# A change to a kernel

A Trainium2 kernel in Tile for eight cores. Each change is traced through the code before it is run; then its result is given, and at the end why.

## The inputs

From the reference program:

~~~python
kernel_name = 'mk_adj_ffn_d1_adj_256_03cdb2'
~~~

The reference program's inputs, by name, type and shape, before any split over the cores:

~~~text
x: bfloat16 [4096, 256]
adj: bfloat16 [4096, 4096]
L0_gnn_W: bfloat16 [256, 256]
L0_gnn_a: bfloat16 [512, 1]
L0_gnn_w_ih: bfloat16 [768, 256]
L0_gnn_w_hh: bfloat16 [768, 256]
L0_gnn_b_ih: bfloat16 [768]
L0_gnn_b_hh: bfloat16 [768]
L0_ffn_gate_w: bfloat16 [256, 16]
L0_ffn_gate_b: bfloat16 [16]
L0_ffn_w1: bfloat16 [16, 256, 512]
L0_ffn_w2: bfloat16 [16, 256, 512]
L0_ffn_w3: bfloat16 [16, 512, 256]
~~~

## The kernel

This version passes the check below. Parts that the changes do not touch are left out, as marked.

~~~python
from contextlib import ExitStack
import concourse.tile as tile
import concourse.bass as bass
from concourse.libnrt import PhysicalAddress, get_dma_mask_from_physical, logical_to_physical_core_id
from concourse import mybir
from concourse import dve_ops
from concourse.masks import make_identity
BF = mybir.dt.bfloat16
F16 = mybir.dt.float16
F32 = mybir.dt.float32
I32 = mybir.dt.int32
U32 = mybir.dt.uint32
ALU = mybir.AluOpType
AF = mybir.ActivationFunctionType
ET = mybir.EngineType
AX = mybir.AxisListType
SH = ("core_a", "core_b", "hbm")
GROUPS = [list(range(8))]
SYNC = mybir.DependencyInfo(mybir.DependencyClass.Sync, mybir.DependencyReason.DATA)
class Plan:
    def __init__(self, start, gap):
        self.ops, self.last_w, self.readers, self.t0, self.gap = [], {}, {}, start, gap
    def add(self, eng, dur, fn, r=(), w=(), at=0.0, bias=0.0):
        i = len(self.ops)
        deps = set()
        for k in r:
            if k in self.last_w:
                deps.add(self.last_w[k])
        for k in w:
            if k in self.last_w:
                deps.add(self.last_w[k])
            deps.update(self.readers.get(k, ()))
        for k in r:
            self.readers.setdefault(k, []).append(i)
        for k in w:
            self.last_w[k] = i
            self.readers[k] = []
        deps.discard(i)
        self.ops.append((eng, dur, fn, sorted(deps), at, bias))
    def issue(self):
        n = len(self.ops)
        rank = [0.0] * n
        for i in range(n - 1, -1, -1):
            eng, dur, fn, deps, at, bias = self.ops[i]
            rank[i] = max(rank[i] + dur, bias)
            for d in deps:
# ... lines 47 to 50 left out
        while left:
            best = None
            for i in left:
                eng, dur, fn, deps, at, bias = self.ops[i]
                if any(done[d] is None for d in deps):
                    continue
                ready = max([self.t0, at] + [done[d] + self.gap for d in deps])
                b = max(ready, free.get(eng, self.t0))
                key = (b, -rank[i], i)
# ... lines 60 to 67 left out
def input_shard_spec():
    return {"x": (SH, None), "adj": (SH, None)}
def kernel(tc, ins, outs):
    nc = tc.nc
    V, A, PE, GP, SP = nc.vector, nc.scalar, nc.tensor, nc.gpsimd, nc.sync
    T4 = range(4)
    def spool(name):
        return tc.sbuf_pool(name=name, bufs=1, reuse_waits="tile")
    chain = []
    def big_dma(out, in_, depth, after=None):
        i = SP.dma_start(out=out, in_=in_)
        if after is not None:
            tc.add_manual_dep(i.ins, after.ins.name, SYNC, reason="behind the exchange")
        if len(chain) >= depth:
            tc.add_manual_dep(i.ins, chain[-depth].ins.name, SYNC, reason="bounded queue")
        chain.append(i)
        return i
    with ExitStack() as top:
        P = top.enter_context(spool("P"))
        psum = top.enter_context(tc.psum_pool(name="ps", bufs=1))
        bk = [psum.tile([128, 512], F32, name="bk%d" % i) for i in range(8)]
        def bb(i):
            return bk[i][:].bitcast(BF)
        xt = P.tile([128, 4, 256], BF, name="xt")
        SP.dma_start(out=xt[:, :, 0:256], in_=ins["x"].rearrange("(t p) d -> p t d", p=128))
        Wt = P.tile([128, 2, 256], BF, name="Wt")
        A.dma_start(out=Wt[:], in_=ins["L0_gnn_W"].rearrange("(k p) f -> p k f", p=128))
        ar = P.tile([4, 128], BF, name="ar")
        SP.dma_start(out=ar[:], in_=ins["L0_gnn_a"].rearrange("(c p) o -> c (p o)", p=128))
        zc = P.tile([128, 1], F32, name="zc")
        V.memset(zc[:], 0.0)
        wrm = P.tile([128, 1], F32, name="wrm")
        A.activation(out=wrm[:], in_=zc[:], func=AF.Exp)
        idb = P.tile([128, 128], BF, name="idb")
        make_identity(nc, idb[:])
        onesb = P.tile([128, 128], BF, name="onesb")
        V.memset(onesb[:], 1.0)
        onesf = P.tile([128, 128], F32, name="onesf")
        V.memset(onesf[:], 1.0)
        mhalf = P.tile([128, 4], F32, name="mhalf")
        V.memset(mhalf[:], -0.5)
        idf = P.tile([128, 128], F32, name="idf")
        V.tensor_copy(idf[:], idb[:])
        tri = P.tile([128, 128], BF, name="tri")
        u16 = P.tile([16, 4, 16], F32, name="u16")
        iota = P.tile([128, 1024], F16, name="iota")
        iot4 = P.tile([128, 4, 16], F32, name="iot4")
        Crz = P.tile([7, 512], BF, name="Crz")
        Cn = P.tile([7, 256], BF, name="Cn")
        Bn = P.tile([2, 256], BF, name="Bn")
        GP.affine_select(out=tri[:], in_=onesb[:], pattern=[[1, 128]], compare_op=ALU.is_gt, fill=0.0, base=0, channel_multiplier=-1)
        GP.affine_select(out=u16[:], in_=onesf[0:16, 0:64].rearrange("p (t e) -> p t e", t=4), pattern=[[0, 4], [1, 16]], compare_op=ALU.is_gt, fill=0.0, base=0, channel_multiplier=-1)
        GP.iota(iota[:], pattern=[[1, 1024]], base=0, channel_multiplier=0, allow_small_or_imprecise_dtypes=True)
        GP.iota(iot4[:], pattern=[[0, 4], [1, 16]], base=0, channel_multiplier=0, allow_small_or_imprecise_dtypes=True)
        e7 = P.tile([128, 7], BF, name="e7")
        V.memset(e7[:], 0.0)
        V.memset(e7[:, 2:5], 1.0)
        selA = P.tile([1, 7], BF, name="selA")
        selB = P.tile([1, 7], BF, name="selB")
        V.memset(selA[:], 0.0)
        V.memset(selA[:, 0:2], 1.0)
        V.memset(selB[:], 0.0)
        V.memset(selB[:, 5:7], 1.0)
        bih = P.tile([1, 768], BF, name="bih")
        bhh = P.tile([1, 768], BF, name="bhh")
        beta = P.tile([7, 1], F32, name="beta")
        V.tensor_scalar(out=beta[:], in0=idf[0:7, 3:4], scalar1=-2.0, scalar2=1.0, op0=ALU.mult, op1=ALU.add)
        xTb = P.tile([128, 2, 512], BF, name="xTb")
        r7 = P.tile([7, 512], BF, name="r7")
        mv = P.tile([128, 4, 2], F32, name="mv")
        std = P.tile([128, 4], F32, name="std")
        rstd = P.tile([128, 4], F32, name="rstd")
        hrs = P.tile([128, 4], F32, name="hrs")
        h32 = P.tile([128, 4, 256], F32, name="h32")
        wcT = P.tile([128, 2, 768], BF, name="wcT")
        whhT = P.tile([128, 2, 768], BF, name="whhT")
        ghn = P.tile([128, 4, 256], F32, name="ghn")
        x1 = P.tile([128, 4, 256], F32, name="x1")
        hp = P.tile([128, 4, 256], BF, name="hp")
        gwf = P.tile([128, 2, 16], F32, name="gwf")
        gbf = P.tile([128, 16], F32, name="gbf")
        cgf = P.tile([128, 16], F32, name="cgf")
        gb = P.tile([128, 16], BF, name="gb")
        gw = P.tile([128, 2, 16], BF, name="gw")
        t8 = P.tile([128, 4, 8], F32, name="t8")
        i8 = P.tile([128, 4, 8], U32, name="i8")
        xnb = P.tile([128, 4, 256], BF, name="xnb")
        NE1 = 9
        wts = {}
        fl = P.tile([1, 2], F32, name="fl")
        fli = P.tile([1, 1], I32, name="fli")
        flo = P.tile([1, 8], F32, name="flo")
        fla = P.tile([1, 8, 8], F32, name="fla")
        def load_expert(pool, e):
            a1 = pool.tile([128, 2, 512], BF, name="w1_%d" % e)
            a2 = pool.tile([128, 2, 512], BF, name="w2_%d" % e)
            a3 = pool.tile([128, 4, 256], BF, name="w3_%d" % e)
            big_dma(a1[:], ins["L0_ffn_w1"][e].rearrange("(k p) h -> p k h", p=128), 4)
            big_dma(a2[:], ins["L0_ffn_w2"][e].rearrange("(k p) h -> p k h", p=128), 4)
            big_dma(a3[:], ins["L0_ffn_w3"][e].rearrange("(k p) o -> p k o", p=128), 4)
            wts[e] = (a1, a2, a3)
        ALLM = {ET.PE, ET.Activation, ET.DVE, ET.Pool, ET.SP}
        with spool("Aa") as S, tc.manual_schedule(engines=ALLM):
            dall = P.tile([32, 512], F32, name="dall")
            xall = P.tile([128, 8, 4, 260], BF, name="xall")
            dl = S.tile([4, 512], F32, name="dl")
            wih = S.tile([128, 6, 256], BF, name="wih")
            whh = S.tile([128, 6, 256], BF, name="whh")
            wihT = S.tile([128, 2, 768], BF, name="wihT")
            adjp = {}
            def load_adj(c, after=None):
                adjp[c] = S.tile([128, 4, 512], BF, name="adjp", tag="adjp", bufs=5)
                return big_dma(adjp[c][:], ins["adj"].rearrange("(t p) j -> p t j", p=128)[:, :, c * 512:(c + 1) * 512], 2, after)
            SP.dma_start(out=bhh[:], in_=ins["L0_gnn_b_hh"].rearrange("(o f) -> o f", o=1))
            SP.dma_start(out=bih[:], in_=ins["L0_gnn_b_ih"].rearrange("(o f) -> o f", o=1))
            big_dma(whh[:], ins["L0_gnn_w_hh"].rearrange("(c p) d -> p c d", p=128), 2)
            coll = tc.collective(replica_groups=GROUPS, shared_outs=[dall[:], xall[:]], sems=3)
# ... lines 185 to 187 left out
            def fill(n, b=7):
                for _ in range(n):
                    PE.matmul(bk[b][:, 0:128], lhsT=onesb[:], rhs=onesb[:], start=True, stop=True)
            for q in range(8):
                PE.matmul(bk[6 + q // 4][:, (q % 4) * 128:(q % 4 + 1) * 128], lhsT=onesb[:], rhs=onesb[:], start=True, stop=True)
            fill(10)
            for k in range(2):
# ... lines 195 to 200 left out
            st = S.tile([128, 4, 6], F32, name="st")
# ... lines 202 to 205 left out
            ve = S.tile([128, 4], F32, name="ve")
            V.tensor_scalar(out=ve[:], in0=mv[:, :, 1], scalar1=1e-5, scalar2=None, op0=ALU.add)
            GP.tensor_tensor(out=rstd[:], in0=ve[:], in1=mhalf[:], op=ALU.pow)
            WT = S.tile([128, 2, 2, 128], BF, name="WT")
            acol = S.tile([128, 4], BF, name="acol")
# ... lines 211 to 219 left out
            M7 = S.tile([128, 4, 7], BF, name="M7")
            nm = S.tile([128, 4, 1], F32, name="nm")
            V.tensor_scalar(out=nm[:], in0=mv[:, :, 0:1], scalar1=-1.0, scalar2=None, op0=ALU.mult)
            V.tensor_copy(M7[:, :, 2:4], nm[:].broadcast_to([128, 4, 2]))
            wax = S.tile([128, 2, 4], BF, name="wax")
            pwv = psm[:, 0:4].rearrange("p (k o) -> p k o", k=2)
            V.tensor_copy(wax[:, :, 0:2], pwv)
            V.tensor_tensor(out=wax[:, :, 2:4], in0=pwv, in1=wax[:, :, 0:2], op=ALU.subtract)
            V.tensor_tensor(out=M7[:, :, 4:5], in0=nm[:], in1=M7[:, :, 2:3], op=ALU.subtract)
            V.tensor_tensor(out=std[:], in0=ve[:], in1=rstd[:], op=ALU.mult)
            stdv = std[:].rearrange("p (t o) -> p t o", o=1)
            V.tensor_copy(M7[:, :, 0:1], stdv)
            V.tensor_tensor(out=M7[:, :, 1:2], in0=stdv, in1=M7[:, :, 0:1], op=ALU.subtract)
            GP.tensor_copy(M7[:, :, 5:7], M7[:, :, 0:2])
            for k in range(2):
                for c in range(6):
                    PE.transpose(bb(4 + k)[:, c * 128:(c + 1) * 128], whh[:, c, k * 128:(k + 1) * 128], idb[:])
            for q, col in enumerate((rstd[:], std[:], nm[:, :, 0])):
                PE.transpose(bk[1][0:4, (q + 1) * 128:(q + 2) * 128], col, idf[:])
            A.activation(out=dl[:, 128:512], in_=bk[1][0:4, 128:512], func=AF.Copy)
            for k in range(2):
                A.activation(out=whhT[:, k, :], in_=bb(4 + k)[:, 0:768], func=AF.Copy)
            q4 = [(kd, h) for kd in range(2) for h in range(2)]
            for (kd, h) in q4:
                PE.matmul(psm[:, 16:18], lhsT=onesb[:], rhs=wax[:, kd, 2 * h:2 * h + 2], start=(kd + h == 0), stop=(kd + h == 2))
            for t in T4:
                for (kd, h) in q4:
                    PE.matmul(psm[:, 32 + t * 2:34 + t * 2], lhsT=xTb[:, kd, t * 128:(t + 1) * 128], rhs=wax[:, kd, 2 * h:2 * h + 2], start=(kd + h == 0), stop=(kd + h == 2))
            mc = S.tile([128, 4, 2], F32, name="mc")
            V.tensor_tensor(out=mc[:], in0=mv[:, :, 0:1].broadcast_to([128, 4, 2]), in1=psm[:, 16:18].rearrange("p (t o) -> p t o", t=1).broadcast_to([128, 4, 2]), op=ALU.mult)
            sd = P.tile([128, 4, 2], F32, name="sd")
            V.tensor_tensor(out=mc[:], in0=psm[:, 32:40].rearrange("p (t o) -> p t o", t=4), in1=mc[:], op=ALU.subtract)
            rstv = rstd[:].rearrange("p (t o) -> p t o", o=1)
            V.tensor_tensor(out=sd[:], in0=mc[:], in1=rstv.broadcast_to([128, 4, 2]), op=ALU.mult)
            crt = {}
            def corr_a(ps_ap, n):
                crt[n] = S.tile([7, n], BF, name="crt%d" % n)
                A.activation(out=crt[n][:], in_=ps_ap, func=AF.Copy, scale=beta[:])
            def corr_v(ps_ap, n, dst):
                V.scalar_tensor_tensor(out=dst, in0=ps_ap, scalar=idf[0:7, 3:4], in1=crt[n][:], op0=ALU.mult, op1=ALU.add)
            PE.transpose(bk[1][0:4, 0:128], sd[:, :, 1], idf[:])
            ready = V.tensor_copy(dl[:, 0:128], bk[1][0:4, 0:128])
            inc = cc.remote_dma_broadcast_einops(dall[:], dl[:], remote_sem=dsem, repeat="R p f -> S (R p) f")
            load_adj(0, after=ready)
            V.tensor_scalar(out=hrs[:], in0=rstd[:], scalar1=0.5, scalar2=None, op0=ALU.mult)
            dgs = S.tile([128, 4, 128], F32, name="dgs")
            for t in T4:
                V.tensor_scalar(out=dgs[:, t, :], in0=idf[:], scalar1=sd[:, t, 0:1], scalar2=None, op0=ALU.mult)
            masks = {}
            turn2 = [0]
            def tbank():
                turn2[0] += 1
                return bb(4 + turn2[0] % 2)
            def mask_t(g):
                c = g // 2
                masks[g] = pt = tbank()
                for jj in range(2):
                    for ti in T4:
                        lo = ((g % 2) * 2 + jj) * 128
                        PE.transpose(pt[:, jj * 512 + ti * 128: jj * 512 + ti * 128 + 128], adjp[c][:, ti, lo:lo + 128], idb[:])
            def mask_e(g):
                mk = S.tile([128, 1024], BF, name="mk%d" % g)
                A.activation(out=mk[:], in_=masks[g], func=AF.Sign)
                masks[g] = mk
            wtb = {}
            def weight_t(src, k):
                wtb[k] = pt = tbank()
                for c in range(6):
                    PE.transpose(pt[:, c * 128:(c + 1) * 128], src[:, c, k * 128:(k + 1) * 128], idb[:])
            def weight_e(dst, k):
                A.activation(out=dst[:, k, :], in_=wtb[k][:, 0:768], func=AF.Copy)
            for t in T4:
                PE.transpose(bb(3)[0:7, 512 + t * 128: 512 + (t + 1) * 128], M7[:, t, :], idb[:])
            held = V.tensor_copy(r7[:], bb(3)[0:7, 512:1024])
            incy = cc.remote_dma_broadcast_einops(xall[:, :, 3, 0:256], xt[:, 3, :], remote_sem=wsem2, repeat="R p d -> S p R d")
            tc.add_manual_dep(cc.last_trigger.ins, held.ins.name, SYNC, reason="behind the scores")
            cc.wait_inc(dsem, inc, acquire=[dall[:]], expected_ns=2500)
            cc.wait_inc(wsem, incx, acquire=[xall[:, :, 0:3]], expected_ns=4000)
            cc.wait_inc(wsem2, incy, acquire=[xall[:, :, 3]], expected_ns=5000)
            coll.__exit__(None, None, None)
            load_adj(1)
            load_adj(2)
            def corr_mm():
                for (bq, lo, n) in ((bk[2], 0, 512), (bk[3], 512, 256)):
                    for k in range(2):
                        PE.matmul(bq[0:7, 0:n], lhsT=e7[:], rhs=whhT[:, k, lo:lo + n], start=(k == 0), stop=False)
                    if n == 512:
                        PE.matmul(bq[0:7, 0:n], lhsT=selA[:], rhs=bih[:, lo:lo + n], start=False, stop=False)
                    PE.matmul(bq[0:7, 0:n], lhsT=selB[:], rhs=bhh[:, lo:lo + n], start=False, stop=True)
            def hidden_n(t):
                tok = slice(t * 128, (t + 1) * 128)
                pg = bk[2 + t // 2][:, (t % 2) * 256:(t % 2) * 256 + 256]
                for k in range(2):
                    PE.matmul(pg, lhsT=xTb[:, k, tok], rhs=whhT[:, k, 512:768], start=(k == 0), stop=False)
                PE.matmul(pg, lhsT=r7[:, tok], rhs=Cn[:], start=False, stop=True)
            def hidden_e(t):
                pg = bk[2 + t // 2][:, (t % 2) * 256:(t % 2) * 256 + 256]
                A.activation(out=ghn[:, t, :], in_=pg, func=AF.Copy, scale=hrs[:, t:t + 1])
            corr_mm()
            PE.matmul(bk[0][:], lhsT=onesf[:], rhs=dgs[:].rearrange("p t i -> p (t i)"), start=True, stop=True)
            corr_a(bk[3][0:7, 0:256], 256)
            corr_v(bk[3][0:7, 0:256], 256, Cn[:])
            corr_a(bk[2][0:7, 0:512], 512)
            mx = S.tile([32, 2], F32, name="mx")
            dg = S.tile([32, 64], F32, name="dg")
            D = P.tile([128, 2], F32, name="D")
            V.tensor_reduce(out=mx[:, 0:1], in_=dall[:, 0:128], axis=AX.X, op=ALU.max)
            V.tensor_scalar(out=dg[:, 0:32], in0=idf[0:32, 0:32], scalar1=mx[:, 0:1], scalar2=None, op0=ALU.mult)
            pmx = bk[1]
            PE.matmul(pmx[:, 0:32], lhsT=onesf[0:32, :], rhs=dg[:, 0:32], start=True, stop=True)
            for q in range(4):
                PE.transpose(pmx[:, 64 + q * 32:96 + q * 32], dall[:, q * 128:(q + 1) * 128], idf[0:32, 0:32])
            V.tensor_reduce(out=D[:, 0:1], in_=pmx[:, 0:32], axis=AX.X, op=ALU.max)
            for t in (2, 3):
                hidden_n(t)
            mask_t(0)
            rl = S.tile([128, 512], F32, name="rl")
            nD = S.tile([128, 1], F32, name="nD")
            V.tensor_scalar(out=nD[:], in0=D[:, 0:1], scalar1=-0.8, scalar2=None, op0=ALU.mult)
            dd = S.tile([128, 32], F32, name="dd")
            V.tensor_scalar(out=dd[:], in0=pmx[:, 64:96], scalar1=D[:, 0:1], scalar2=None, op0=ALU.subtract)
            jc = S.tile([128, 2, 32], F32, name="jc")
            V.tensor_copy(jc[:].rearrange("p a j -> p (a j)"), pmx[:, 128:192])
            Rb = S.tile([128, 512], BF, name="Rb")
            Gj = S.tile([128, 32], F32, name="Gj")
            Aj = S.tile([128, 32], F32, name="Aj")
            A.activation(out=rl[:], in_=bk[0][:], func=AF.Exp, scale=-0.8, bias=nD[:])
            A.activation(out=Gj[:], in_=dd[:], func=AF.Exp, scale=0.2)
            A.activation(out=Aj[:], in_=dd[:], func=AF.Exp)
            mask_e(0)
            for t in (2, 3):
                hidden_e(t)
            V.tensor_scalar(out=Rb[:], in0=rl[:], scalar1=1.0, scalar2=None, op0=ALU.min)
            xcol = xall[:].rearrange("p r t f -> p (r t) f")
            for q in range(2):
                jq = jc[:, q, :].rearrange("p (j o) -> p j o", o=1)
                GP.tensor_copy(xcol[:, :, 256 + 2 * q:257 + 2 * q], jq)
                GP.tensor_tensor(out=xcol[:, :, 257 + 2 * q:258 + 2 * q], in0=jq, in1=xcol[:, :, 256 + 2 * q:257 + 2 * q], op=ALU.subtract)
            V.tensor_tensor(out=Gj[:], in0=Gj[:], in1=pmx[:, 96:128], op=ALU.mult)
            V.tensor_tensor(out=Aj[:], in0=Aj[:], in1=pmx[:, 96:128], op=ALU.mult)
            load_adj(3)
            load_adj(4)
            big_dma(wih[:], ins["L0_gnn_w_ih"].rearrange("(c p) d -> p c d", p=128), 2)
            SP.dma_start(out=Bn[:], in_=ins["L0_gnn_b_ih"].rearrange("(o f) -> (o f)", o=1)[512:768].partition_broadcast(2))
            SP.dma_start(out=gb[:], in_=ins["L0_ffn_gate_b"].rearrange("(o f) -> (o f)", o=1).partition_broadcast(128))
            SP.dma_start(out=gw[:], in_=ins["L0_ffn_gate_w"].rearrange("(k p) e -> p k e", p=128))
            plan = Plan(20.7, 0.15)
            for c in (5, 6, 7):
                plan.add("SP", 0.1, lambda c=c: load_adj(c), r=("adj%d" % (c - 5),), w=("adj%d" % c,))
            Tt = {}
            def ts(g, jj):
                if jj == 0:
                    Tt[g] = S.tile([128, 1024], BF, name="T", tag="T", bufs=5)
                jt = 2 * g + jj
                V.tensor_scalar(out=Tt[g][:, jj * 512:(jj + 1) * 512], in0=Rb[:], scalar1=Gj[:, jt:jt + 1], scalar2=Aj[:, jt:jt + 1], op0=ALU.mult, op1=ALU.max)
            def on_pool(g):
                return g in (2, 5, 8, 11, 14)
            def tt(g):
                (GP if on_pool(g) else V).tensor_tensor(out=masks[g][:], in0=Tt[g][:], in1=masks[g][:], op=ALU.mult)
            acc = [bk[0], bk[1], bk[6], bk[7]]
            prz = [bk[2], bk[3], bk[4], bk[5]]
            seen = [0] * 4
            def attend(g, ti):
                for jj in range(2):
                    jt = 2 * g + jj
                    PE.matmul(acc[ti][:, 0:260], lhsT=masks[g][:, jj * 512 + ti * 128: jj * 512 + (ti + 1) * 128], rhs=xall[:, jt // 4, jt % 4, :], start=(seen[ti] == 0), stop=(seen[ti] == 31))
                    seen[ti] += 1
            def hidden_rz(t):
                tok = slice(t * 128, (t + 1) * 128)
                for k in range(2):
                    PE.matmul(prz[t][:], lhsT=xTb[:, k, tok], rhs=whhT[:, k, 0:512], start=(k == 0), stop=False)
                PE.matmul(prz[t][:], lhsT=r7[:, tok], rhs=Crz[:], start=False, stop=False)
            def fold(kd):
                for kf in range(2):
                    PE.matmul(bk[2][:], lhsT=WT[:, kf, kd, :], rhs=wihT[:, kf, 0:512], start=(kf == 0), stop=(kf == 1))
                for kf in range(2):
                    PE.matmul(bk[3][:, 0:256], lhsT=WT[:, kf, kd, :], rhs=wihT[:, kf, 512:768], start=(kf == 0), stop=(kf == 1))
            def fold_e(kd):
                A.activation(out=wcT[:, kd, 0:512], in_=bk[2][:], func=AF.Copy)
                A.activation(out=wcT[:, kd, 512:768], in_=bk[3][:, 0:256], func=AF.Copy)
            def h_rows(t):
                GP.tensor_scalar(out=h32[:, t, :], in0=xt[:, t, 0:256], scalar1=mv[:, t, 0:1], scalar2=rstd[:, t:t + 1], op0=ALU.subtract, op1=ALU.mult)
            def gate_weights():
                for k in range(2):
                    PE.matmul(bk[3][:, 496:512], lhsT=onesb[:], rhs=gw[:, k, :], start=(k == 0), stop=(k == 1))
            def gate_centre():
                V.tensor_copy(cgf[:], bk[3][:, 496:512])
                V.scalar_tensor_tensor(out=gwf[:], in0=cgf[:].rearrange("p (o e) -> p o e", o=1).broadcast_to([128, 2, 16]), scalar=-1.0 / 256, in1=gw[:], op0=ALU.mult, op1=ALU.add)
            add = plan.add
            tk = [0]
            def bank():
                tk[0] += 1
                return "tb%d" % (tk[0] % 2)
            arrive = {0: 0, 1: 22.9, 2: 24.5, 3: 26.0, 4: 27.5, 5: 30.0, 6: 31.5, 7: 33.0}
            side = []
            def side_jobs(i):
                if i in (2, 3):
                    t = i - 2
                    add("PE", 0.4, lambda: hidden_n(t), w=("b2",))
                    add("ACT", 0.36, lambda: hidden_e(t), r=("b2",), w=("ghn%d" % t,))
                if i in (4, 5, 6, 7):
                    t = i - 4
                    add("Pool", 1.2, lambda: h_rows(t), w=("h%d" % t,), at=38.0 + 2 * t)
                if i in (8, 9):
                    k, key = i - 8, bank()
                    add("PE", 0.42, lambda: weight_t(wih, k), w=(key,), at=31.0)
                    add("ACT", 0.7, lambda: weight_e(wihT, k), r=(key,), w=("wihT%d" % k,))
                if i in (10, 11):
                    kd = i - 10
                    add("PE", 0.8, lambda: fold(kd), r=("wihT0", "wihT1"), w=("b2", "b3"))
                    add("ACT", 0.85, lambda: fold_e(kd), r=("b2", "b3"), w=("wc",))
                if i == 12:
                    add("PE", 0.05, gate_weights, w=("b3",))
                    add("DVE", 0.25, gate_centre, r=("b3",), w=("gwf",))
                    add("Pool", 0.14, lambda: GP.tensor_copy(gbf[:], gb[:]), w=("gbf",), at=38.0)
            def spread():
                V.tensor_reduce(out=mx[:, 1:2], in_=dall[:, 0:128], axis=AX.X, op=ALU.min)
                V.tensor_scalar(out=dg[:, 32:64], in0=idf[0:32, 0:32], scalar1=mx[:, 1:2], scalar2=None, op0=ALU.mult)
            def spread_b():
                PE.matmul(bk[3][:, 448:480], lhsT=onesf[0:32, :], rhs=dg[:, 32:64], start=True, stop=True)
            def spread_c():
                V.tensor_reduce(out=D[:, 1:2], in_=bk[3][:, 448:480], axis=AX.X, op=ALU.min)
                V.tensor_scalar(out=fl[:, 0:1], in0=D[0:1, 1:2], scalar1=D[0:1, 0:1], scalar2=-60.0, op0=ALU.subtract, op1=ALU.is_lt)
            add("DVE", 0.4, spread, w=("sp",), at=41.0)
            add("PE", 0.3, spread_b, r=("sp",), w=("b3",), at=41.0)
            add("DVE", 0.2, spread_c, r=("b3",), w=("fl",), at=41.0)
            add("DVE", 0.65, lambda: corr_v(bk[2][0:7, 0:512], 512, Crz[:]), w=("Crz", "b2"), at=23.5)
            for g in range(16):
                if g >= 1:
                    key = bank()
                    add("PE", 0.54, lambda g=g: mask_t(g), r=("adj%d" % (g // 2),), w=(key,), at=arrive[g // 2])
                    add("ACT", 0.9, lambda g=g: mask_e(g), r=(key,), w=("mk%d" % g,))
                for jj in range(2):
                    add("DVE", 0.33, lambda g=g, jj=jj: ts(g, jj), w=("T%d" % (g % 5),), at=21.3)
                add("Pool" if on_pool(g) else "DVE", 2.07 if on_pool(g) else 0.6, lambda g=g: tt(g), r=("T%d" % (g % 5),), w=("mk%d" % g,))
                for ti in T4:
                    add("PE", 0.27, lambda g=g, ti=ti: attend(g, ti), r=("mk%d" % g, "at%d" % ti), bias=30.0 + 8.0 * (3 - ti))
                side_jobs(g)
            def many(shape, dt, nm):
                return [S.tile(shape, dt, name="%s%d" % (nm, t)) for t in T4]
            rden = S.tile([128, 4], F32, name="rden")
            red = S.tile([128, 4, 2], F32, name="red")
            hpT = many([128, 2, 128], BF, "hpT")
            def quarter(nm):
                w = S.tile([128, 4, 512], BF, name=nm, tag="adjp", bufs=5)[:].rearrange("p a b -> p (a b)").bitcast(F32)
                return w
            wa_, wb_ = quarter("thA"), quarter("thB")
            th = [w[:, i * 512:(i + 1) * 512] for w in (wa_, wb_) for i in range(2)]
            q1, nn, xs = [[w[:, i * 256:(i + 1) * 256] for i in T4] for w in (quarter("q1"), quarter("nn"), quarter("xs"))]
            def gru_sum(t):
                V.tensor_reduce(out=red[:, t, :], in_=acc[t][:, 256:260].rearrange("p (a b) -> p a b", b=2), axis=AX.X, op=ALU.add)
                V.reciprocal(rden[:, t:t + 1], red[:, t, 0:1])
                V.tensor_scalar(out=rden[:, t:t + 1], in0=rden[:, t:t + 1], scalar1=std[:, t:t + 1], scalar2=None, op0=ALU.mult)
                V.tensor_scalar(out=red[:, t, 1:2], in0=red[:, t, 1:2], scalar1=rden[:, t:t + 1], scalar2=None, op0=ALU.mult)
            def gru_hp(t):
                A.activation(out=hp[:, t, :], in_=acc[t][:, 0:256], func=AF.Identity, scale=rden[:, t:t + 1], bias=red[:, t, 1:2])
            def tpv(t):
                return acc[t][:, 264:392].bitcast(BF)
            def gru_t(t):
                for k in range(2):
                    PE.transpose(tpv(t)[:, k * 128:(k + 1) * 128], hp[:, t, k * 128:(k + 1) * 128], idb[:])
            def gru_te(t):
                if t % 2:
                    A.activation(out=hpT[t][:].rearrange("p k i -> p (k i)"), in_=tpv(t), func=AF.Copy)
                else:
                    V.tensor_copy(hpT[t][:].rearrange("p k i -> p (k i)"), tpv(t))
            def gru_a(t):
                for k in range(2):
                    PE.matmul(prz[t][:], lhsT=hpT[t][:, k, :], rhs=wcT[:, k, 0:512], start=False, stop=(k == 1))
            def gru_a2(t):
                PE.matmul(acc[t][:, 0:256], lhsT=r7[0:2, t * 128:(t + 1) * 128], rhs=Bn[:], start=True, stop=False)
                for k in range(2):
                    PE.matmul(acc[t][:, 0:256], lhsT=hpT[t][:, k, :], rhs=wcT[:, k, 512:768], start=False, stop=(k == 1))
            def gru_th(t):
                A.activation(out=th[t], in_=prz[t][:], func=AF.Tanh, scale=hrs[:, t:t + 1])
            def gru_b1(t):
                V.scalar_tensor_tensor(out=q1[t], in0=th[t][:, 0:256], scalar=1.0, in1=ghn[:, t, :], op0=ALU.add, op1=ALU.mult)
            def gru_b2(t):
                V.scalar_tensor_tensor(out=q1[t], in0=acc[t][:, 0:256], scalar=rstd[:, t:t + 1], in1=q1[t], op0=ALU.mult, op1=ALU.add)
            def gru_n(t):
                A.activation(out=nn[t], in_=q1[t], func=AF.Tanh)
            def gru_z1(t):
                V.scalar_tensor_tensor(out=xs[t], in0=th[t][:, 256:512], scalar=1.0, in1=h32[:, t, :], op0=ALU.add, op1=ALU.mult)
            def gru_z2(t):
                V.scalar_tensor_tensor(out=xs[t], in0=xs[t], scalar=0.5, in1=xt[:, t, :], op0=ALU.mult, op1=ALU.add)
            def gru_z3(t):
                GP.tensor_scalar(out=th[t][:, 256:512], in0=th[t][:, 256:512], scalar1=-0.5, scalar2=0.5, op0=ALU.mult, op1=ALU.add)
            def gru_c1(t):
                V.tensor_tensor(out=q1[t], in0=th[t][:, 256:512], in1=nn[t], op=ALU.mult)
            def gru_c2(t):
                V.tensor_tensor(out=x1[:, t, :], in0=q1[t], in1=xs[t], op=ALU.add)
            lg = S.tile([128, 4, 16], F32, name="lg")
            st2 = S.tile([128, 4, 6], F32, name="st2")
            mv2 = S.tile([128, 4, 2], F32, name="mv2")
            nmr = S.tile([128, 4], F32, name="nmr")
            ve2 = S.tile([128, 4], F32, name="ve2")
            rs2 = S.tile([128, 4], F32, name="rs2")
            x1T = [th[t][:, 0:256].rearrange("p (k i) -> p k i", k=2) for t in T4]
            def gate_t(t):
                for k in range(2):
                    PE.transpose(prz[t][:, k * 128:(k + 1) * 128], x1[:, t, k * 128:(k + 1) * 128], idf[:])
            def gate_te(t):
                A.activation(out=th[t][:, 0:256], in_=prz[t][:, 0:256], func=AF.Copy)
            def gate_st(t):
                V.bn_stats(out=st2[:, t, :], in_=x1[:, t, :])
                V.bn_aggr(out=mv2[:, t, :], in_=st2[:, t, :])
                V.tensor_scalar(out=ve2[:, t:t + 1], in0=mv2[:, t, 1:2], scalar1=1e-5, scalar2=None, op0=ALU.add)
            def gate_rs(t):
                GP.tensor_tensor(out=rs2[:, t:t + 1], in0=ve2[:, t:t + 1], in1=mhalf[:, 0:1], op=ALU.pow)
            def gate_mm(t):
                for k in range(2):
                    PE.matmul(prz[t][:, 256:272], lhsT=x1T[t][:, k, :], rhs=gwf[:, k, :], start=(k == 0), stop=(k == 1))
            def gate_pick(t):
                V.scalar_tensor_tensor(out=lg[:, t, :], in0=prz[t][:, 256:272], scalar=rs2[:, t:t + 1], in1=gbf[:], op0=ALU.mult, op1=ALU.add)
                V.max(t8[:, t, :], lg[:, t, :])
                V.max_index(i8[:, t, :], t8[:, t, :], lg[:, t, :])
            def normed_b(t):
                GP.tensor_scalar(out=nmr[:, t:t + 1], in0=mv2[:, t, 0:1], scalar1=rs2[:, t:t + 1], scalar2=-1.0, op0=ALU.mult, op1=ALU.mult)
            def normed(t):
                A.activation(out=xnb[:, t, :], in_=x1[:, t, :], func=AF.Identity, scale=rs2[:, t:t + 1], bias=nmr[:, t:t + 1])
            przk = ["b2", "b3", "tb0", "tb1"]
            for t in T4:
                def K(nm, t=t):
                    return "%s.%d" % (nm, t)
                def op(eng, dur, fn, r="", w="", t=t, K=K):
                    add(eng, dur, lambda: fn(t), r=tuple(K(k) for k in r.split()), w=tuple(K(k) for k in w.split()), bias=34.0 + 8.0 * (3 - t))
                add("PE", 0.81, lambda t=t: hidden_rz(t), r=("Crz",), w=(przk[t], K("prz")), bias=34.0 + 8.0 * (3 - t))
                add("DVE", 0.65, lambda t=t: gru_sum(t), w=("at%d" % t, K("sum")), bias=34.0 + 8.0 * (3 - t))
                op("ACT", 0.45, gru_hp, "sum", "hp")
                op("PE", 0.14, gru_t, "hp", "tp")
                op("DVE" if t % 2 == 0 else "ACT", 0.26, gru_te, "tp", "hpT")
                add("PE", 0.53, lambda t=t: gru_a(t), r=(K("hpT"), "wc"), w=(K("prz"),), bias=34.0 + 8.0 * (3 - t))
                add("PE", 0.4, lambda t=t: gru_a2(t), r=(K("hpT"), "wc"), w=(K("an"), K("hp")), bias=34.0 + 8.0 * (3 - t))
                op("ACT", 0.57, gru_th, "prz", "th thz")
                add("DVE", 0.33, lambda t=t: gru_b1(t), r=(K("th"), "ghn%d" % t), w=(K("q"),), bias=34.0 + 8.0 * (3 - t))
                op("DVE", 0.4, gru_b2, "an", "q")
                op("ACT", 0.31, gru_n, "q", "n")
                add("DVE", 0.33, lambda t=t: gru_z1(t), r=(K("thz"), "h%d" % t), w=(K("xs"),), bias=34.0 + 8.0 * (3 - t))
                op("Pool", 0.37, gru_z3, "", "thz")
                op("DVE", 0.33, gru_z2, "", "xs")
                op("DVE", 0.33, gru_c1, "thz n", "q")
                op("DVE", 0.33, gru_c2, "q xs", "x1")
                op("PE", 0.27, gate_t, "x1", "prz")
                op("ACT", 0.27, gate_te, "prz", "th")
                op("DVE", 0.55, gate_st, "x1", "ve")
                op("Pool", 0.5, gate_rs, "ve", "rs")
                add("PE", 0.25, lambda t=t: gate_mm(t), r=(K("th"), "gwf"), w=(K("prz"),), bias=34.0 + 8.0 * (3 - t))
                add("DVE", 0.4, lambda t=t: gate_pick(t), r=(K("prz"), K("rs"), "gbf"), w=(K("i8"),), bias=34.0 + 8.0 * (3 - t))
                op("Pool", 0.24, normed_b, "rs ve", "nmr")
                op("ACT", 0.49, normed, "rs nmr x1", "xnb")
            def idle():
                for _ in range(3):
                    PE.matmul(bk[0][:, 392:512], lhsT=onesb[:], rhs=onesb[:, 0:120], start=True, stop=True)
            for i in range(22):
                add("PE", 0.3, idle, r=("sum.3",), w=("idle",), at=58.0 + 0.55 * i)
            plan.issue()
            for e in range(NE1):
# ... lines 577 to 580 left out
        e12 = S2.tile([128, 4, 2], F32, name="e12")
        oh1 = S2.tile([128, 4, 16], BF, name="oh1")
        oh2 = S2.tile([128, 4, 16], BF, name="oh2")
        oh = S2.tile([128, 4, 16], BF, name="oh")
        cT = S2.tile([16, 128], F32, name="cT")
        pm = S2.tile([128, 2, 4, 16], F32, name="pm")
        pos = S2.tile([128, 2, 4], F32, name="pos")
        ci = P.tile([1, 32], I32, name="ci")
        xg = S2.tile([128, 2, 1536], BF, name="xg")
        yT = S2.tile([128, 2, 1536], BF, name="yT")
        Gs = S2.tile([128, 8, 512], BF, name="Gs")
        Sd = S2.tile([128, 4, 2, 1024], BF, name="Sd")
        dgg = S2.tile([128, 4, 2, 128], BF, name="dgg")
        gd = S2.tile([128, 4], F32, name="gd")
        gt = S2.tile([128, 4], F32, name="gt")
        g12 = S2.tile([128, 2, 4], F32, name="g12")
        def route(Ss):
# ... lines 598 to 605 left out
            if Ss is not None:
                fill(14)
            PE.matmul(pr[:, 0:64], lhsT=tri[:], rhs=oh[:].rearrange("p t e -> p (t e)"), start=True, stop=False)
            for t in range(1, 4):
                for t2 in range(t):
                    PE.matmul(pr[:, t * 16:(t + 1) * 16], lhsT=onesb[:], rhs=oh[:, t2, :], start=False, stop=False)
            PE.matmul(pr[:, 0:64], lhsT=cT[:], rhs=u16[:].rearrange("p t e -> p (t e)"), start=False, stop=True)
            PE.matmul(po[0:1, 0:16], lhsT=cT[:, 0:1], rhs=idf[0:16, 0:16], start=True, stop=True)
            PE.matmul(po[0:1, 16:32], lhsT=cT[:, 0:1], rhs=u16[:, 0, :], start=True, stop=True)
            if Ss is not None:
                fill(12)
# ... lines 617 to 642 left out
            for c in range(2):
                for d in range(2):
                    if d == 0:
                        A.activation(out=xg[:, d, c * 512:(c + 1) * 512], in_=pxg[c * 2 + d][:], func=AF.Copy)
                    else:
                        V.tensor_copy(xg[:, d, c * 512:(c + 1) * 512], pxg[c * 2 + d][:])
            V.tensor_scalar(out=g12[:, 0, :], in0=gt[:], scalar1=0.5, scalar2=0.5, op0=ALU.mult, op1=ALU.add)
# ... lines 650 to 653 left out
        with tc.sbuf_pool(name="B1", bufs=1, reuse_waits="tile") as S3, tc.manual_schedule(engines={ET.PE}):
            Ss = S3.tile([128, 4, 1024], BF, name="Ss")
# ... lines 656 to 663 left out
        S = top.enter_context(spool("B2"))
        cn, of = [], []
        def load_sizes(q):
            cn.extend(nc.values_load_multi_w_load_instructions(ci[0:1, 4 * q:4 * q + 4], engines=[ET.PE, ET.Activation, ET.DVE], min_val=1, max_val=256, skip_runtime_bounds_check_because="bounded by construction")[1])
            of.extend(nc.values_load_multi_w_load_instructions(ci[0:1, 16 + 4 * q:20 + 4 * q], engines=[ET.Activation, ET.DVE, ET.Pool], min_val=0, max_val=1024, skip_runtime_bounds_check_because="bounded by construction")[1])
            for e in range(4 * q, 4 * q + 4):
                PE.move_shape([PE.shape_register(e), PE.shape_register(16 + e)], [[(1, cn[e]), (1, 1), (1, 1), (1, 1)], [(2, cn[e]), (1, 1), (1, 1), (1, 1)]])
                A.move_shape([A.shape_register(e)], [[(1, cn[e] * 2), (1, 1), (1, 1), (1, 1)]])
                V.move_shape([V.shape_register(e)], [[(1, cn[e] * 2), (1, 1), (1, 1), (1, 1)]])
# ... lines 673 to 675 left out
        def rows_in(e):
            if e % 4 == 0:
                load_sizes(e // 4)
            if e == 0:
                xes[0] = xg[:, :, 0:256]
                return
            xes[e] = S.tile([128, 2, 256], BF, name="xe", tag="xe", bufs=4)
            GP.tensor_copy(xes[e][:], xg[:, :, bass.ds(of[e], 256)])
        def front(u):
            e, hf = units[u]
            sp2, sp = PE.shape_register(16 + e), PE.shape_register(e)
            for wi in range(2):
                for b in range(2):
                    hb = hf * 2 + b
                    for k in range(2):
                        PE.matmul(bk[3 * wi + sets[u]][:, b:512:2].shape_from_register(sp2), lhsT=wts[e][wi][:, k, hb * 128:(hb + 1) * 128], rhs=xes[e][:, k, :].shape_from_register(sp), start=(k == 0), stop=(k == 1))
        def silu(u):
            s1s[u] = S.tile([128, 512], BF, name="s1", tag="s1", bufs=3)
            sa_ = A.shape_register(units[u][0])
            A.activation(out=s1s[u][:].shape_from_register(sa_), in_=bk[sets[u]][:].shape_from_register(sa_), func=AF.Silu)
        def gate(u):
            hids[u] = S.tile([128, 512], BF, name="hid", tag="hid", bufs=4)
            sv = V.shape_register(units[u][0])
            V.custom_op(dve_ops.TENSOR_MUL_SAT, out=hids[u][:].shape_from_register(sv), in0=s1s[u][:].shape_from_register(sv), in1=bk[3 + sets[u]][:].shape_from_register(sv), s0=3.3e38, s1=-3.3e38)
        def back(u):
            e, hf = units[u]
            sp2, sp = PE.shape_register(16 + e), PE.shape_register(e)
            y = bk[6 + e % 2][:].rearrange("p (d n) -> p d n", d=2)
            for b in range(2):
                hb = hf * 2 + b
                for db in range(2):
                    PE.matmul(y[:, db, :].shape_from_register(sp), lhsT=wts[e][2][:, hb, db * 128:(db + 1) * 128], rhs=hids[u][:, b:512:2].shape_from_register(sp2), start=(hb == 0 and db == 0), stop=(hb == 3 and db == 1))
        def rows_out(e):
            y = bk[6 + e % 2][:].rearrange("p (d n) -> p d n", d=2)
            if e % 2:
                V.tensor_copy(yT[:, :, bass.ds(of[e], 256)], y)
            else:
                A.activation(out=yT[:, :, bass.ds(of[e], 256)], in_=y, func=AF.Copy)
        def map_mm(m):
            for t in T4:
                for o in range(2):
                    PE.matmul(bk[maps[m]][:, t * 128:(t + 1) * 128], lhsT=Sd[:, t, o, m * 128:(m + 1) * 128], rhs=dgg[:, t, o, :], start=(o == 0), stop=(o == 1))
        def map_out(m):
            if m % 2 == 0:
                A.activation(out=Gs[:, m, :], in_=bk[maps[m]][:], func=AF.Copy)
            else:
                V.tensor_copy(Gs[:, m, :], bk[maps[m]][:])
        ffn = Plan(0.0, 0.2)
        turn = 0
        for u, (e, hf) in enumerate(units):
            turn += 1
            sets[u] = c = turn % 3
            if hf == 0:
                ffn.add("Pool", 0.55 if e else 0.01, lambda e=e: rows_in(e), w=("xe%d" % (e % 4),))
            ffn.add("PE", 0.28, lambda u=u: front(u), r=("xe%d" % (e % 4),), w=("a%d" % c, "b%d" % c))
            ffn.add("ACT", 0.17, lambda u=u: silu(u), r=("a%d" % c,), w=("s%d" % (u % 3),))
            ffn.add("DVE", 0.17, lambda u=u: gate(u), r=("b%d" % c, "s%d" % (u % 3)), w=("h%d" % (u % 4),))
            ffn.add("PE", 0.14, lambda u=u: back(u), r=("h%d" % (u % 4),), w=("y%d" % (e % 2),))
            if hf == 1:
                if e == 15:
                    ffn.add("ACT", 0.3, lambda: A.activation(out=yT[:, 0, bass.ds(of[15], 256)], in_=bk[7][:, 0:256], func=AF.Copy), r=("y1",))
                    ffn.add("DVE", 0.33, lambda: V.tensor_copy(yT[:, 1, bass.ds(of[15], 256)], bk[7][:, 256:512]), r=("y1",))
                    continue
                ffn.add("DVE" if e % 2 else "ACT", 0.6 if e % 2 else 0.48, lambda e=e: rows_out(e), r=("y%d" % (e % 2),), w=("yT",))
            if u % 4 == 1:
                m = u // 4
                turn += 1
                maps[m] = c = turn % 3
                ffn.add("PE", 0.54, lambda m=m: map_mm(m), w=("a%d" % c,))
                ffn.add("DVE" if m % 2 else "ACT", 0.6 if m % 2 else 0.48, lambda m=m: map_out(m), r=("a%d" % c,), w=("Gs%d" % m,))
        with tc.manual_schedule(engines={ET.PE, ET.Activation, ET.DVE, ET.Pool}):
            ffn.issue()
        ys = S.tile([128, 8, 256], BF, name="ys")
        oall = Sd[:].rearrange("p t o n -> p (t o n)").rearrange("p (t r d) -> p t r d", t=4, r=8)
        outl = [hp[:, t, :] for t in T4]
        def combine_rows():
            for q, b in enumerate((0, 1, 6, 7)):
                for mm in range(2):
                    for db in range(2):
                        PE.transpose(bb(b)[:, mm * 256 + db * 128: mm * 256 + (db + 1) * 128], yT[:, db, (2 * q + mm) * 128:(2 * q + mm + 1) * 128], idb[:])
                dst = ys[:, 2 * q:2 * q + 2, :].rearrange("p m d -> p (m d)")
                if q % 2:
                    V.tensor_copy(dst, bb(b)[:, 0:512])
                else:
                    A.activation(out=dst, in_=bb(b)[:, 0:512], func=AF.Copy)
        def combine_tile(t):
            pot = bk[2 + t]
            for m in range(8):
                PE.matmul(pot[:, 0:256], lhsT=Gs[:, m, t * 128:(t + 1) * 128], rhs=ys[:, m, :], start=(m == 0), stop=(m == 7))
            V.tensor_tensor(out=outl[t], in0=pot[:, 0:256], in1=x1[:, t, :], op=ALU.add)
        def store(t):
            SP.dma_start(out=outs[0].rearrange("(r t p) d -> t p r d", p=128, t=4)[t], in_=oall[:, t])
# ... lines 768 to 783 left out
        def combine_send():
            with tc.collective(replica_groups=GROUPS, shared_outs=[oall], sems=4) as cc:
                for t in T4:
                    combine_tile(t)
                    inc = cc.remote_dma_broadcast_einops(oall[:, t], outl[t], remote_sem=cc.sems[t], repeat="R p d -> S p R d")
                    cc.wait_inc(cc.sems[t], inc, acquire=[oall[:, t]])
            for t in T4:
                store(t)
        V.tensor_reduce(out=fli[:], in_=fla[:].rearrange("p r f -> p (r f)"), axis=AX.X, op=ALU.max)
        combine_rows()
        combine_gather()
        flag = nc.values_load_multi_w_load_instructions(fli[0:1, 0:1], engines=[ET.PE, ET.Activation, ET.DVE, ET.Pool, ET.SP], min_val=0, max_val=1, skip_runtime_bounds_check_because="a comparison")[1][0]
        with tc.If(flag != 0, preferred_fallthrough_block=True, label="rare"):
            sf = Sd[:].rearrange("p t o n -> p (t o n)").bitcast(F32)
            gf = Gs[:].rearrange("p m n -> p (m n)").bitcast(F32)
            top_g = [1536]
            def small(n, parts=128):
                top_g[0] += n
                return gf[0:parts, top_g[0] - n:top_g[0]]
# ... lines 803 to 813 left out
            def rows_of(col, dst):
                for t in T4:
                    V.tensor_scalar(out=dgv[:, t, :], in0=idf[:], scalar1=col[:, t:t + 1], scalar2=None, op0=ALU.mult)
                PE.matmul(bk[2][:], lhsT=onesf[:], rhs=dgs, start=True, stop=True)
                V.tensor_copy(dst, bk[2][:])
            for q in range(2):
# ... lines 820 to 823 left out
            for c in range(8):
                for q in range(4):
                    V.tensor_scalar(out=sel, in0=onesf[0:32, :], scalar1=idf[0:32, 4 * c + q:4 * c + q + 1], scalar2=None, op0=ALU.mult)
                    PE.matmul(bk[3][:, q * 128:(q + 1) * 128], lhsT=sel, rhs=dall[:, 0:128], start=True, stop=True)
                V.tensor_scalar(out=dpl, in0=bk[3][:], scalar1=dm1, scalar2=None, op0=ALU.subtract)
                for t in T4:
# ... lines 830 to 866 left out
            for q in range(4):
                off = nc.values_load_multi_w_load_instructions(ci[0:1, 16 + 4 * q:20 + 4 * q], engines=[ET.Activation, ET.DVE], min_val=0, max_val=1024, skip_runtime_bounds_check_because="bounded by construction")[1]
                for e in range(4 * q, 4 * q + 4):
                    xe = S.tile([128, 2, 256], BF, name="xe", tag="xe", bufs=4)
# ... lines 871 to 892 left out
~~~

## The check

Each version is built for the chip and then run in the instruction-level simulator with its race detector on. The run must end, and the outputs must be finite and agree with the reference within bounds. A version can fail by a data race, a semaphore race, a deadlock, NaN or inf, wrong values, a read of memory that it has not written, or a refusal by the build. The simulator fills memory that was never written with NaN and refuses most reads of bytes that still belong to an earlier tile. Tile gives a tile its slot at its first write; tiles of one tag take their slots in the order in which the code first writes them, while other ready work may be reordered; a deadlock over slots is found when the kernel is built.

## Change 1, to the kernel above

~~~diff
--- before.py
+++ after.py
@@ -297,15 +297,14 @@
             cc.wait_inc(wsem, incx, acquire=[xall[:, :, 0:3]], expected_ns=4000)
             cc.wait_inc(wsem2, incy, acquire=[xall[:, :, 3]], expected_ns=5000)
             coll.__exit__(None, None, None)
-            load_adj(1)
+            load_adj(1, after=held)
             load_adj(2)
-            def corr_mm():
-                for (bq, lo, n) in ((bk[2], 0, 512), (bk[3], 512, 256)):
-                    for k in range(2):
-                        PE.matmul(bq[0:7, 0:n], lhsT=e7[:], rhs=whhT[:, k, lo:lo + n], start=(k == 0), stop=False)
-                    if n == 512:
-                        PE.matmul(bq[0:7, 0:n], lhsT=selA[:], rhs=bih[:, lo:lo + n], start=False, stop=False)
-                    PE.matmul(bq[0:7, 0:n], lhsT=selB[:], rhs=bhh[:, lo:lo + n], start=False, stop=True)
+            def corr_mm(bq, lo, n):
+                for k in range(2):
+                    PE.matmul(bq[0:7, 0:n], lhsT=e7[:], rhs=whhT[:, k, lo:lo + n], start=(k == 0), stop=False)
+                if n == 512:
+                    PE.matmul(bq[0:7, 0:n], lhsT=selA[:], rhs=bih[:, lo:lo + n], start=False, stop=False)
+                PE.matmul(bq[0:7, 0:n], lhsT=selB[:], rhs=bhh[:, lo:lo + n], start=False, stop=True)
             def hidden_n(t):
                 tok = slice(t * 128, (t + 1) * 128)
                 pg = bk[2 + t // 2][:, (t % 2) * 256:(t % 2) * 256 + 256]
@@ -315,10 +314,8 @@
             def hidden_e(t):
                 pg = bk[2 + t // 2][:, (t % 2) * 256:(t % 2) * 256 + 256]
                 A.activation(out=ghn[:, t, :], in_=pg, func=AF.Copy, scale=hrs[:, t:t + 1])
-            corr_mm()
+            corr_mm(bk[2], 0, 512)
             PE.matmul(bk[0][:], lhsT=onesf[:], rhs=dgs[:].rearrange("p t i -> p (t i)"), start=True, stop=True)
-            corr_a(bk[3][0:7, 0:256], 256)
-            corr_v(bk[3][0:7, 0:256], 256, Cn[:])
             corr_a(bk[2][0:7, 0:512], 512)
             mx = S.tile([32, 2], F32, name="mx")
             dg = S.tile([32, 64], F32, name="dg")
@@ -330,8 +327,6 @@
             for q in range(4):
                 PE.transpose(pmx[:, 64 + q * 32:96 + q * 32], dall[:, q * 128:(q + 1) * 128], idf[0:32, 0:32])
             V.tensor_reduce(out=D[:, 0:1], in_=pmx[:, 0:32], axis=AX.X, op=ALU.max)
-            for t in (2, 3):
-                hidden_n(t)
             mask_t(0)
             rl = S.tile([128, 512], F32, name="rl")
             nD = S.tile([128, 1], F32, name="nD")
@@ -347,8 +342,6 @@
             A.activation(out=Gj[:], in_=dd[:], func=AF.Exp, scale=0.2)
             A.activation(out=Aj[:], in_=dd[:], func=AF.Exp)
             mask_e(0)
-            for t in (2, 3):
-                hidden_e(t)
             V.tensor_scalar(out=Rb[:], in0=rl[:], scalar1=1.0, scalar2=None, op0=ALU.min)
             xcol = xall[:].rearrange("p r t f -> p (r t) f")
             for q in range(2):
@@ -410,13 +403,17 @@
             def bank():
                 tk[0] += 1
                 return "tb%d" % (tk[0] % 2)
-            arrive = {0: 0, 1: 22.9, 2: 24.5, 3: 26.0, 4: 27.5, 5: 30.0, 6: 31.5, 7: 33.0}
+            arrive = {0: 0, 1: 23.4, 2: 25.0, 3: 26.6, 4: 28.2, 5: 30.5, 6: 32.0, 7: 33.5}
             side = []
             def side_jobs(i):
-                if i in (2, 3):
-                    t = i - 2
-                    add("PE", 0.4, lambda: hidden_n(t), w=("b2",))
-                    add("ACT", 0.36, lambda: hidden_e(t), r=("b2",), w=("ghn%d" % t,))
+                if i == 2:
+                    add("PE", 0.6, lambda: corr_mm(bk[3], 512, 256), w=("b3",), at=27.0)
+                    add("ACT", 0.35, lambda: corr_a(bk[3][0:7, 0:256], 256), r=("b3",), w=("crt256",))
+                    add("DVE", 0.4, lambda: corr_v(bk[3][0:7, 0:256], 256, Cn[:]), r=("crt256",), w=("Cn", "b3"))
+                if i in (3, 4, 5, 6):
+                    th_, kb = i - 3, "b2" if i < 5 else "b3"
+                    add("PE", 0.4, lambda: hidden_n(th_), r=("Cn",), w=(kb,))
+                    add("ACT", 0.36, lambda: hidden_e(th_), r=(kb,), w=("ghn%d" % th_,))
                 if i in (4, 5, 6, 7):
                     t = i - 4
                     add("Pool", 1.2, lambda: h_rows(t), w=("h%d" % t,), at=38.0 + 2 * t)
~~~

### Trace

1. The diff, hunk by hunk.
 - `load_adj(1, after=held)`: one extra Sync edge, from the DVE copy into `r7` to the SP load of adjp slot 1.
 - `corr_mm` takes `(bq, lo, n)` and no longer loops over `bk[2]` and `bk[3]`.
 - The direct call is now only `corr_mm(bk[2], 0, 512)`. The `corr_a` and `corr_v` calls for 256 (`crt256`, `Cn`, bank 3) leave this place.
 - `hidden_n` and `hidden_e` for t = 2, 3 (bank 3, `ghn`) leave this place.
 - `arrive` numbers rise by about half a microsecond.
 - `side_jobs`: i = 2 adds corr_mm, corr_a and corr_v on "b3", "crt256" and "Cn". i = 3..6 adds all four hidden rows on "b2"/"b3".

2. The new edge. `held` is bound by `held = V.tensor_copy(r7[:], bb(3)[0:7, 512:1024])` before the collective closes. Could SP wait on something that waits on SP? `held` needs the PE transposes of `M7`, which come from `mv`, `rstd` and `std`; none reads adjp. `big_dma` also gives this load an edge to `chain[-2]`: the chain is whh, adj0, so that is whh. Can an edge cross `coll.__exit__`? `load_adj(2)` takes `chain[-2]`, which is adj0, issued inside the collective, so such a crossing was already there. No cycle appears.

3. The split `corr_mm`. The bank 2 call has n = 512: two matmuls on `whhT`, one `selA`, one `selB`, with start at k = 0 and stop last. The bank 3 call has lo = 512, n = 256: two matmuls and `selB`. These are the same instructions and shapes as before. Each call is one closure, so nothing in the plan lands between its start and stop on PE.

4. Who writes `Cn` before it is read? `hidden_n` reads `rhs=Cn[:]`. The only remaining writer is the i = 2 `corr_v`, with `w=("Cn", "b3")`. All four hidden jobs carry `r=("Cn",)` and are added at i = 3, 4, 5, 6, after i = 2. `Plan.add` puts the last writer into deps, and `issue` skips an op with `any(done[d] is None for d in deps)`. So `Cn` is written earlier in program order, and Tile adds the semaphore from the real access.

5. Is `crt[256]` there when `corr_v` runs? The dictionary entry is made inside `corr_a`, when the lambda is called. `corr_v` has `r=("crt256",)`, which the `corr_a` op writes, so the KeyError or unwritten read cannot occur. It is the same 7 x 256 bf16 tile as before, in the same pool; space does not grow.

6. Closures. At i = 4 both `th_ = 1` and `t = 0` are live in one call. The hidden lambdas use `th_`, while the `h_rows` lambda uses `t`. Each `side_jobs` call has its own frame, so the values stay apart: i = 3 gives row 0 in b2, i = 4 row 1 in b2, i = 5 row 2 in b3, i = 6 row 3 in b3. `hidden_n` uses `bk[2 + t // 2]`: rows 0, 1 in bank 2 and rows 2, 3 in bank 3. Keys and banks agree. The list `th` is another name.

7. Bank 2. The first key writer is `corr_v(bk[2]...)` with `w=("Crz", "b2")`, added before the loop. hidden_n(0) depends on it, so the 512-wide correction is read before columns 0:256 are overwritten. hidden_n(1) writes 256:512 with a start that clears bits over the bank on the quadrants written; by then row 0 has ended and, through the hidden_e reader, been evacuated. The Trainium skill's page "PSUM — Partial Sum Buffer" says the clear touches bits, not data, so nothing finished is lost.

8. Bank 3. `spread_b` (w b3) and `spread_c` (r b3) are added before the loop with `at=41.0`. The new corr_mm therefore depends on them, and its `at=27.0` has no effect: it comes after 41. Does that break anything? The order becomes spread_b, spread_c, corr_mm, corr_a, corr_v, row 2, row 3, fold. spread_c reads 448:480 before the overwrite. fold (i = 10) writes b2 and b3 after the hidden_e readers. `gate_weights` follows the folds at i = 12. The chain is late but acyclic.

9. `ghn` readers. `gru_b1` has `r=(K("th"), "ghn%d" % t)`, and all four keys now have a writer in the plan, added earlier in the code. `hrs` was written before the plan, `r7` by `held`. The removed ghn2/ghn3 writes are thus replaced under the same names.

10. Slots. adj5..7 keep their keys, and the `quarter` tiles on tag adjp are first written in the GRU, after `fold`, whose `wihT` path is unchanged. T slots are untouched. An issue order that respects deps gives each engine a consistent order, so the plan's data dependencies themselves create no deadlock.

11. Transpose banks: the plan names "tb%d" from `tk` in add order, while `tbank()` counts `turn2` in issue order. `mask_t(0)` takes turn 1, so add number k gets bank 4 + (k+1)%2 when the orders agree. Can the changed times swap two issues harmfully? By the printed durations mask 8's evacuation ends near 30.4, so mask 9 (key tb0) may go near 30.5, ahead of weight 0 with `at=31.0`. Mask 9 then takes turn 10, bank 4, whose mask 7 was evacuated; weight 0 takes turn 11, bank 5, after mask 8's evacuation, on which mask 9 depended. No live data is hit there.

12. The far end: hidden_rz(2) writes `bk[4]` under key tb0, and mask 15 is turn 18, bank 4, under tb1. Could hidden_rz(2) be issued before mask 15? Its only plan dependence on that bank is tb0's last reader, so the key does not forbid it. The rank favours masks and attend ops for low ti (biases to 54) over hidden_rz(2) (bias 42), and PE is loaded: about 8.6 of mask work and 17 of attend work from 20.7 on. The swap in step 11 would let tb0 run ahead of tb1, though. Parts of `issue` are left out, so this order cannot be fixed on paper. It would not be a race, because Tile orders the accesses.

13. Weighing. Data flow, keys, closures, PSUM groups and the new edge close. The riskiest new access is hidden_n's read of `Cn`, closed by `r=("Cn",)` against `w=("Cn", "b3")`. The open point is the bank parity of step 12 under shifted times, a possible fault (F) that the printed lines do not establish. The forecast is that the version passes, probably slower than intended because of the 41.0 wait.

Verdict before the run: it passes the check (chance of passing: 75 in 100).

### Result

The version passed the check.

## Why change 1 passed

A near version read memory that it had not written, or went out of bounds:

~~~text
concourse.bass_interp.WorkerFailure: Worker process crashed during simulation: 1 (exit code 1), 2 (exit code 1), 3 (exit code 1), 4 (exit code 1), 5 (exit code 1), 6 (exit code 1), 7 (exit code 1), 8 (exit code 1)
Worker 1 raised RuntimeError: Attempt to read data for sbuf tensor ghn_164 (id: 38) accessed memory that's uninitialized
(The other workers' errors are in this exception's `raised`, and on stderr.)
~~~

From that version to this one:

~~~diff
--- before.py
+++ after.py
@@ -301,10 +301,9 @@
             load_adj(2)
             def corr_mm(bq, lo, n):
-                if n:
-                    for k in range(2):
-                        PE.matmul(bq[0:7, 0:n], lhsT=e7[:], rhs=whhT[:, k, lo:lo + n], start=(k == 0), stop=False)
-                    if n == 512:
-                        PE.matmul(bq[0:7, 0:n], lhsT=selA[:], rhs=bih[:, lo:lo + n], start=False, stop=False)
-                    PE.matmul(bq[0:7, 0:n], lhsT=selB[:], rhs=bhh[:, lo:lo + n], start=False, stop=True)
+                for k in range(2):
+                    PE.matmul(bq[0:7, 0:n], lhsT=e7[:], rhs=whhT[:, k, lo:lo + n], start=(k == 0), stop=False)
+                if n == 512:
+                    PE.matmul(bq[0:7, 0:n], lhsT=selA[:], rhs=bih[:, lo:lo + n], start=False, stop=False)
+                PE.matmul(bq[0:7, 0:n], lhsT=selB[:], rhs=bhh[:, lo:lo + n], start=False, stop=True)
             def hidden_n(t):
                 tok = slice(t * 128, (t + 1) * 128)
@@ -413,7 +412,7 @@
                     add("DVE", 0.4, lambda: corr_v(bk[3][0:7, 0:256], 256, Cn[:]), r=("crt256",), w=("Cn", "b3"))
                 if i in (3, 4, 5, 6):
-                    t, kb = i - 3, "b2" if i < 5 else "b3"
-                    add("PE", 0.4, lambda: hidden_n(t), r=("Cn",), w=(kb,))
-                    add("ACT", 0.36, lambda: hidden_e(t), r=(kb,), w=("ghn%d" % t,))
+                    th_, kb = i - 3, "b2" if i < 5 else "b3"
+                    add("PE", 0.4, lambda: hidden_n(th_), r=("Cn",), w=(kb,))
+                    add("ACT", 0.36, lambda: hidden_e(th_), r=(kb,), w=("ghn%d" % th_,))
                 if i in (4, 5, 6, 7):
                     t = i - 4
~~~

All four hidden rows are now queued from inside `side_jobs`, so each deferred lambda must still hold its own row when `plan.issue()` calls it. The break would come at i = 4, 5, 6, where the same call also runs `t = i - 4` for `h_rows`. The line that keeps it right is `th_, kb = i - 3, "b2" if i < 5 else "b3"`: the lambdas use `hidden_n(th_)` and `hidden_e(th_)`, which the later assignment cannot change.

The near version wrote `t, kb = i - 3, ...`. Python lambdas read a variable when called, so i = 3, 4, 5, 6 gave rows 0, 0, 1, 2 and row 3 of `ghn` was never written, although the key `"ghn%d" % t`, evaluated when added, still promised it. The message names `ghn_164` as uninitialized; the reader is likely `gru_b1(3)`, through `in1=ghn[:, t, :]`. The other differing line, `if n:`, changes nothing for n = 512 or 256.

The deciding rule is Python's late binding, seen in the code; the unwritten-read refusal is from the message. `Cn` is also in order: `r=("Cn",)` follows `w=("Cn", "b3")`.

On a chip. No chip run of this version is shown, and a pass in the simulator leaves that open.

The trace in hindsight. Step 6 decided it: it saw two names in one frame and listed rows 0 to 3 with their banks. Step 9 added that all four `ghn` keys now have a writer. Step 13 put the riskiest access at `Cn`; the near run shows it was the row binding.

Step 12 is false in "about 8.6 of mask work" from 20.7 on: `mask_t(0)` is outside the plan, so 15 masks of 0.54 give 8.1. The 17 of attend work recounts as 64 times 0.27, 17.28.

Step 11's "near 30.4" is a guess that the printed lines do not fix, and step 12 rested on left-out parts of `issue`. The pass settles, for this run, that the feared bank 4 order did no visible damage. The mismatch of key and bank is still in the passing version.

To carry over. When work moves into deferred lambdas inside a function that assigns the same variable again, evaluate each lambda's variable at call time and list the rows actually written; a dependency key formatted at add time can name a row that no call writes.
